# A change to a kernel

A Trainium2 kernel in raw Bass. Each change is traced through the code before it is run; then its result is given, and at the end why.

## The inputs

The reference program's inputs, by name, type and shape:

~~~text
x: float32 [32, 128, 128]
ctx_1024: float32 [32, 128, 128]
L0_attn_Wq: float32 [128, 1024]
L0_attn_Wk: float32 [128, 1024]
L0_attn_Wv: float32 [128, 1024]
L0_attn_Wo: float32 [1024, 128]
L0_attn_betas: float32 [1, 16, 1, 64]
L0_xattn_Wq: float32 [128, 128]
L0_xattn_Wk: float32 [128, 128]
L0_xattn_Wv: float32 [128, 128]
L0_ffn_Wg: float32 [128, 8]
L0_ffn_bg: float32 [8]
L0_ffn_W1: float32 [8, 128, 512]
L0_ffn_b1: float32 [8, 512]
L0_ffn_W2: float32 [8, 512, 128]
L0_ffn_b2: float32 [8, 128]
~~~

## The kernel

This version passes the check below. Parts that the changes do not touch are left out, as marked.

~~~python
from contextlib import ExitStack
import numpy as np
import concourse.bass as bass
from concourse import mybir
F32 = mybir.dt.float32
U32 = mybir.dt.uint32
ALU = mybir.AluOpType
ACT = mybir.ActivationFunctionType
X = mybir.AxisListType.X
P = 128
B = 32
D = 128
H = 16
SEG = 2
L = 64
DK = 64
C = 16
J = L // H
HF = C * DK
BANK = 512
EPS = 1e-5
SM_SCALE = 1.0 / np.sqrt(DK)
E = 8
HID = 512
FT = HID // P
G = 4
NG = B // G
NT = B + E - 1
def shape_constants():
    ident = np.eye(P, dtype=np.float32)
    tok = np.arange(P)
    head, seg = (tok % L) // J, tok // L
    same = head[:, None] == head[None, :]
    both = same.astype(np.float32)
    first = (same & (seg[:, None] == 0)).astype(np.float32)
    half = D // 2
    scale_vec = (np.arange(0, D, 2, dtype=np.float32) + np.float32(0.4 * D)) / np.float32(1.4 * D)
    pos = np.arange(P, dtype=np.float32)
    scale = scale_vec[None, :] ** (pos / np.float32(512.0))[:, None]
# ... lines 40 to 58 left out
CONST_AT = {}
# ... lines 60 to 66 left out
def run_steps(eng, step, n, peeled=1):
# ... lines 68 to 76 left out
def is_step(t, *values):
    return isinstance(t, int) and t in values
# ... lines 79 to 81 left out
def norm_dve(dve, stats, n, ready, sq_ready):
# ... lines 83 to 87 left out
    dve.tensor_tensor(var, col(2), col(5), ALU.add).then_inc(ready, 1)
# ... lines 89 to 91 left out
    dve.scalar_tensor_tensor(rstd, tmp, 0.25, tmp, ALU.mult, ALU.mult).then_inc(ready, 1)
    dve.wait_ge(ready, 2)
    dve.tensor_tensor(var, var, rstd, ALU.add).then_inc(ready, 1)
    dve.wait_ge(sq_ready, 1)
    dve.reciprocal(rstd, n["dev"][:, :]).then_inc(ready, 1)
    dve.wait_ge(ready, 4)
    dve.tensor_tensor(tmp, rstd, rstd, ALU.mult).then_inc(ready, 1)
    dve.wait_ge(ready, 5)
    dve.tensor_tensor(tmp, tmp, var, ALU.mult).then_inc(ready, 1)
    dve.wait_ge(ready, 6)
    dve.tensor_scalar(tmp, tmp, -0.5, 1.5, ALU.mult, ALU.add).then_inc(ready, 1)
# ... lines 103 to 109 stand in the diff
        def sem(name):
            return ctx.enter_context(nc.semaphore(name))
        def cst(name):
            return const[:, CONST_AT[name][0]:CONST_AT[name][1]]
        w_k, w_q, w_v = sb("w_k", [P, HF]), sb("w_q", [P, HF]), sb("w_v", [P, HF])
# ... lines 115 to 130 stand in the diff
        s_exp = sb("s_exp", [P, H, L])
        row_sum = sb("row_sum", [P, H])
        row_rec = sb("row_rec", [P, H])
        sq_sum = sb("sq_sum", [P, H])
# ... lines 135 to 158 stand in the diff
        sq_summed, sq_inv, sqn_ready = sem("sq_summed"), sem("sq_inv"), sem("sqn_ready")
        ps_turned, psT_evac = sem("ps_turned"), sem("psT_evac")
        mem_ready, mem_evac = sem("mem_ready"), sem("mem_evac")
        att_ready, att_evac = sem("att_ready"), sem("att_evac")
        out_ready, res_ready = sem("out_ready"), sem("res_ready")
        NLOAD = 6
        block = ctx.enter_context(nc.Block())
        @block.sync
        def _(sp):
            sp.dma_start(r_all[:, :, :], x.rearrange("b p d -> p b d")).then_inc(loaded, 16)
            sp.dma_start(const[:, :], consts).then_inc(loaded, 16)
            sp.dma_start(w_k[:, :], Wk).then_inc(loaded, 16)
# ... lines 171 to 213 stand in the diff
                    stage_x(t + 1, 1 - p)
                if two:
# ... lines 216 to 239 stand in the diff
                                           row_rec[:, s].unsqueeze(2).to_broadcast([P, 8, L]), ALU.mult).then_inc(p_ready, 1)
# ... lines 241 to 247 stand in the diff
                    last = pe.transpose(banks[g][:, i * P:(i + 1) * P], r_all[:, 4 * g + i, :], cst("ident"))
                last.then_inc(xt_ready, 1)
# ... lines 250 to 276 stand in the diff
                        pe.wait_ge(sqn_ready, t)
                    if f % 2 == 0:
                        pe.wait_ge(p_ready, 2 * u + f // 2 + 1)
# ... lines 280 to 392 stand in the diff
                            c = slice(8 * hh, 8 * hh + 8)
# ... lines 394 to 466 stand in the diff
                    dve.wait_ge(exp_cut, 2 * t + 1)
# ... lines 468 to 510 stand in the diff
                    for hh in range(2):
                        s = slice(8 * hh, 8 * hh + 8)
                        dve.wait_ge(exped, 2 * t + hh + 1)
                        dve.tensor_reduce(row_sum[:, s], s_exp[:, s, :], X, ALU.add).then_inc(row_summed, 1)
                        dve.wait_ge(row_summed, 2 * t + hh + 1)
                        dve.reciprocal(row_rec[:, s], row_sum[:, s]).then_inc(row_inv, 1)
# ... lines 517 to 533 stand in the diff
        def sb(name, shape):
            return ctx.enter_context(nc.sbuf_tensor(name, shape, F32))
        def sem(name):
            return ctx.enter_context(nc.semaphore(name))
        def cst(name):
            return const[:, CONST_AT[name][0]:CONST_AT[name][1]]
        def four(ap):
            return ap.unsqueeze(1).to_broadcast([P, G, P])
        wq, wk, wv = sb("r_wq", [P, D]), sb("r_wk", [P, D]), sb("r_wv", [P, D])
        wq_rot, wk_rot = sb("wq_rot", [P, D]), sb("wk_rot", [P, D])
# ... lines 544 to 554 left out
        bank = {n: ctx.enter_context(nc.psum_tensor(f"r_{n}", [P, BANK], F32)) for n in names}
# ... lines 556 to 562 left out
        v_done, v_evac = sem("v_done"), sem("rv_evac")
        scored, decayed = sem("r_scored"), sem("decayed")
# ... lines 565 to 567 left out
        def _(sp):
            sp.dma_start(wq[:, :], Wq).then_inc(w_loaded, 16)
            sp.dma_start(wk[:, :], Wk).then_inc(w_loaded, 16)
            sp.dma_start(wv[:, :], Wv).then_inc(w_loaded, 16)
            def step(half, p, one, two):
                t = 2 * half + p
                if one:
                    if not is_step(t, 0, 1):
                        sp.wait_ge(cx_turned, t - 1)
                    sp.dma_start(cx[p][:, :, :], ctx_in[bass.ds(G * t, G)].rearrange("b p d -> p b d")).then_inc(cx_loaded[p], 16)
# ... lines 578 to 587 left out
            def step(half, p, one, two):
                t = 2 * half + p
                if one:
                    pool.wait_ge(scaled, 4 * t + 2)
                    if not is_step(t, 0, 1):
                        pool.wait_ge(scored, t - 1)
                    pool.tensor_tensor(qh[p][:, :, :], q_cos[:, :, :], q_sin[:, :, :], ALU.add).then_inc(qh_ready, 1)
                    pool.wait_ge(scaled, 4 * t + 4)
                    pool.tensor_tensor(kh[p][:, :, :], k_cos[:, :, :], k_sin[:, :, :], ALU.add).then_inc(kh_ready, 1)
            run_steps(pool, step, NG)
        @block.tensor
        def _(pe):
            def step(half, p, one, two):
# ... lines 601 to 603 left out
                hq = half if p == 1 else half - 1
# ... lines 605 to 652 left out
            def step(half, p, one, two):
                t = 2 * half + p
                if one:
                    act.wait_ge(cx_turned, t + 1)
                    if not is_step(t, 0):
                        act.wait_ge(v_done, t)
                    act.activation(cxT[:, :, :], bank["cxt"][:, :].rearrange("p (g t) -> p g t", g=G), ACT.Copy).then_inc(cxT_evac, 1)
                    act.wait_ge(x1_turned, t + 1)
                    act.activation(x1T[:, :, :], bank["x1t"][:, :].rearrange("p (g t) -> p g t", g=G), ACT.Copy).then_inc(x1T_evac, 1)
                    act.wait_ge(v_done, t + 1)
                    if not is_step(t, 0, 1):
                        act.wait_ge(out_done, t - 1)
                    act.activation(vh[p][:, :, :], bank["x1t"][:, :].rearrange("p (g t) -> p g t", g=G), ACT.Copy).then_inc(v_evac, 1)
            run_steps(act, step, NG)
        @block.vector
        def _(dve):
            norm_dve(dve, stats, norm, dev_in, dev_out)
            dve.wait_ge(w_loaded, 48)
            for w, rot in ((wq, wq_rot), (wk, wk_rot)):
                pairs = w[:, :].rearrange("p (i two) -> p i two", two=2)
                turned = rot[:, :].rearrange("p (i two) -> p i two", two=2)
                dve.tensor_scalar(turned[:, :, 0:1], pairs[:, :, 1:2], -1.0, None, ALU.mult).then_inc(rot_ready, 1)
                dve.tensor_copy(turned[:, :, 1:2], pairs[:, :, 0:1]).then_inc(rot_ready, 1)
            def step(half, p, one, two):
# ... lines 677 to 692 left out
                    dve.tensor_tensor(sc[:, :, :], bank["score"][:, :].rearrange("p (g t) -> p g t", g=G), four(cst("decay")),
                                      ALU.mult).then_inc(decayed, 1)
# ... lines 695 to 702 left out
                if two:
                    dve.wait_ge(out_done, u + 1)
                    dve.wait_ge(x1_ready, u + 1)
                    rb = r_all[:, bass.ds(G * u, G), :]
# ... lines 707 to 714 left out
def gate_phase(nc, const, r_all, stats, top, place, tile_expert, w1b, Wg, bg, b1, sorted_x):
    with ExitStack() as ctx:
        def sb(name, shape):
            return ctx.enter_context(nc.sbuf_tensor(name, shape, F32))
        def sem(name):
            return ctx.enter_context(nc.semaphore(name))
        def cst(name):
            return const[:, CONST_AT[name][0]:CONST_AT[name][1]]
# ... lines 723 to 732 left out
        after, expert_f = sb("after", [P, NT, E - 1]), sb("expert_f", [P, NT])
# ... lines 734 to 741 left out
        done, exp_done = sem("gate_done"), sem("gate_exp")
# ... lines 743 to 778 left out
            def step(half, p, one, two):
                t = 2 * half + p
                if one:
                    act.wait_ge(x2_turned, t + 1)
                    if not is_step(t, 0, 1):
                        act.wait_ge(gated, t - 1)
                    act.activation(x2T[p][:, :, :], turn[p][:, :].rearrange("p (g t) -> p g t", g=G), ACT.Copy).then_inc(x2T_evac, 1)
# ... lines 786 to 790 left out
            def step(half, p, one, two):
                t = 2 * half + p
                if one:
                    pool.wait_ge(x2_ready, t + 1)
                    pool.tensor_copy(r_all[:, bass.ds(G * t, G), :], x2[p][:, :, :]).then_inc(x2_kept, 1)
# ... lines 796 to 891 left out
def expert_phase(nc, const, w1b, w2, b2r, tile_expert, sorted_x, sorted_y):
    with ExitStack() as ctx:
        def sb(name, shape):
            return ctx.enter_context(nc.sbuf_tensor(name, shape, F32))
        def sem(name):
            return ctx.enter_context(nc.semaphore(name))
        def two(name, shape):
            return [sb(f"{name}{i}", shape) for i in range(2)]
        def banks(name):
            return [ctx.enter_context(nc.psum_tensor(f"{name}{i}", [P, BANK], F32)) for i in range(2)]
        ident = const[:, CONST_AT["ident"][0]:CONST_AT["ident"][1]]
        xs = sb("xs", [P, NT + 1, D])
        x_cur, xT, w1_cur = two("e_x", [P, D]), two("e_xT", [P, P]), two("w1_cur", [P, HID + FT])
        hT, y = two("hT", [P, FT, P]), two("y", [P, D])
        turn_bank, y_bank = banks("e_turn"), banks("y_bank")
# ... lines 907 to 909 left out
        pad_done, x_staged, turned, xT_evac = sem("pad_done"), sem("e_x_staged"), sem("e_turned"), sem("e_xT_evac")
        w1_staged, hid, hid_done = sem("w1_staged"), sem("hid"), sem("hid_done")
        y_done, y_added = sem("y_done"), sem("y_added")
        stored = [sem(f"y_stored{i}") for i in range(2)]
# ... lines 914 to 923 left out
            def step(half, p, one, two):
                if two:
                    u, q = 2 * half + p - 1, 1 - p
                    sp.wait_ge(y_added, u + 1)
                    sp.dma_start(out_rows[:, bass.ds(u, 1), :].rearrange("p o d -> p (o d)"), y[q][:, :]).then_inc(stored[q], 16)
# ... lines 929 to 942 left out
            def step(half, p, one, two):
                if one:
                    stage(2 * half + p + 1, 1 - p)
# ... lines 946 to 981 left out
            def step(half, p, one, two):
                t = 2 * half + p
                if one:
                    for f in range(FT):
                        part = f // (FT // 2)
                        if f % (FT // 2) == 0:
                            act.wait_ge(hid, 2 * t + part + 1)
                        if f == 0 and not is_step(t, 0, 1):
                            act.wait_ge(y_done, t - 1)
                        act.activation(hT[p][:, f, :], h_bank[p][part][:, f * P:(f + 1) * P], ACT.Silu,
                                       bias=w1_cur[p][:, HID + f:HID + f + 1]).then_inc(hid_done, 1)
# ... lines 993 to 1020 left out
def finish_phase(nc, r_all, stats, top, place, sorted_y, out):
    with ExitStack() as ctx:
        def sb(name, shape):
            return ctx.enter_context(nc.sbuf_tensor(name, shape, F32))
        def sem(name):
            return ctx.enter_context(nc.semaphore(name))
# ... lines 1027 to 1031 left out
        stored = [sem(f"o_stored{i}") for i in range(2)]
        block = ctx.enter_context(nc.Block())
        @block.gpsimd
        def _(pool):
            for b in range(B):
                pool.indirect_dma_start(y_tok[:, b, :], None, sorted_y,
                                        bass.IndirectOffsetOnAxis(ap=place[:, b:b + 1], axis=0)).then_inc(gathered[b // G], 16)
        @block.sync
        def _(sp):
            for g in range(NG):
                sp.wait_ge(o_ready, g + 1)
                sp.dma_start(out[G * g:G * g + G].rearrange("b p d -> p b d"), o[g % 2][:, :, :]).then_inc(stored[g % 2], 16)
            for i in range(2):
                sp.wait_ge(stored[i], 16 * NG // 2)
# ... lines 1046 to 1049 left out
        def _(dve):
# ... lines 1051 to 1060 left out
            norm_dve(dve, stats, norm, dev_in, dev_out)
            for g in range(NG):
                if g >= 2:
                    dve.wait_ge(stored[g % 2], 16 * (g // 2))
                for i in range(G):
                    b = G * g + i
                    last = dve.tensor_scalar(o[g % 2][:, i, :], r_all[:, b, :], norm["mean"][:, b:b + 1], norm["rstd"][:, b:b + 1],
                                             ALU.subtract, ALU.mult)
                last.then_inc(o_ready, 1)
def build(nc, x, context, Wq, Wk, Wv, Wo, betas, xWq, xWk, xWv, Wg, bg, W1, b1, W2, b2, consts, out):
    with ExitStack() as ctx:
# ... lines 1072 to 1082 stand in the diff
        top = ctx.enter_context(nc.sbuf_tensor("top", [P, B], F32))
        place = ctx.enter_context(nc.sbuf_tensor("place", [P, B], U32))
        tile_expert = ctx.enter_context(nc.sbuf_tensor("tile_expert", [P, NT], U32))
        preload = ((sorted_x.rearrange("(t p) d -> p t d", p=P), None),
                   (w1b[:, :, 0:HID], W1.rearrange("e d h -> d e h")),
                   (w2[:, :, :, :], W2.rearrange("e (f p) d -> p e f d", p=P)),
                   (b2r[:, :, :], b2.rearrange("(o e) d -> o e d", o=1).to_broadcast([P, E, D])))
        retention_phase(nc, const, r_all, stats, context, xWq, xWk, xWv, preload)
        gate_phase(nc, const, r_all, stats, top, place, tile_expert, w1b, Wg, bg, b1, sorted_x)
        expert_phase(nc, const, w1b, w2, b2r, tile_expert, sorted_x, sorted_y)
# ... lines 1093 to 1114 left out
~~~

## The check

Each version is built for the chip and then run in the instruction-level simulator with its race detector on. The run must end, and the outputs must be finite and agree with the reference within bounds. A version can fail by a data race, a semaphore race, a deadlock, NaN or inf, wrong values, a read of memory that it has not written, or a refusal by the build. The simulator fills memory that was never written with NaN and refuses most reads of bytes that still belong to an earlier tile. The race detector takes semaphore waits and drains, with what follows from them, as order. Queue order serves between TensorE's matmuls and transposes, except in the row-tile case below; on another engine it does not order a compute instruction's write after an earlier compute instruction's read, whatever the distance. It also counts as data races, when nothing orders them, two engines on one PSUM bank and 32-partition quadrant, reads included; two matmuls from different row tiles of one tiling mode into one bank and quadrant; and two Pool instructions in which different Q7 cores both read or both write the same 16 partitions, the cores being counted from each operand's start partition. A wait on an engine's compute instruction covers its earlier compute instructions. Most reads of SBUF or PSUM bytes last written under another tensor's name are refused, padding included.

## Change 1, to the kernel above

~~~diff
--- before.py
+++ after.py
@@ -103,7 +103,7 @@
     dve.wait_ge(ready, 7)
     dve.tensor_tensor(rstd, rstd, tmp, ALU.mult).then_inc(ready, 1)
     dve.wait_ge(ready, 8)
-def attention_phase(nc, consts, const, r_all, stats, x, Wq, Wk, Wv, Wo, betas, scratch_qv, scratch_v):
+def attention_phase(nc, consts, const, r_all, stats, x, Wq, Wk, Wv, Wo, betas, scratch_qv, scratch_z):
     with ExitStack() as ctx:
         def sb(name, shape):
             return ctx.enter_context(nc.sbuf_tensor(name, shape, F32))
@@ -115,16 +115,15 @@
         w_o = sb("w_o", [P, C // 2, D])
         xT = sb("xT", [P, B + 1, P])
         x_cur = [sb(f"x_cur{i}", [P, P]) for i in range(2)]
-        gate = sb("gate", [P, DK])
-        ungate = sb("ungate", [P, DK])
+        gate = sb("gate", [L, DK])
+        ungate = sb("ungate", [P, H, DK])
         qk_tok = sb("qk_tok", [P, C, 2 * DK])
         e_qk = sb("e_qk", [P, C, 2 * DK])
-        v_tok = sb("v_tok", [P, C, DK])
-        qv_out = sb("qv_out", [P, C, 3 * DK])
-        v_un = sb("v_un", [P, C, DK])
+        qv_out = sb("qv_out", [P, C, 2 * DK])
         k_sum = sb("k_sum", [P, DK])
-        z = sb("z", [P, 2, DK])
-        zg = sb("zg", [P, 2, DK])
+        z = sb("z", [L, 2, DK])
+        zg = sb("zg", [L, 2, DK])
+        zg_all = sb("zg_all", [P, H, 2, DK])
         qT = sb("qT", [DK, P, C])
         kT = sb("kT", [DK, P, C])
         s_max = sb("s_max", [P, H])
@@ -135,24 +134,24 @@
         sq_rec = sb("sq_rec", [P, H])
         ps = sb("ps", [P, H, 2 * DK])
         psT = sb("psT", [P, H, P])
-        pos_qv = [sb(f"pos_qv{i}", [P, H, 3 * DK]) for i in range(2)]
-        lhs = [sb(f"lhs{i}", [P, SEG, H, DK]) for i in range(2)]
+        pos_qv = [sb(f"pos_qv{i}", [P, H, 2 * DK]) for i in range(2)]
+        lhs = sb("lhs", [P, SEG, H, DK])
         attT = sb("attT", [P, C // 2, P])
         banks = [ctx.enter_context(nc.psum_tensor(f"bank{i}", [P, BANK], F32)) for i in range(8)]
         proj_bank, turn_bank, score_bank, mix_bank = banks[0:2], banks[2:4], banks[4:6], banks[6:8]
+        qk_bank = turn_bank + score_bank
         loaded = sem("loaded")
         beta_loaded = sem("beta_loaded")
         xt_ready, xt_evac = sem("xt_ready"), sem("xt_evac")
         tanh_ready, gate_ready = sem("tanh_ready"), sem("gate_ready")
-        x_pad, v_pad, x_staged = sem("x_pad"), sem("v_pad"), sem("x_staged")
+        x_pad, x_staged = sem("x_pad"), sem("x_staged")
         k_proj, q_proj, v_proj = sem("k_proj"), sem("q_proj"), sem("v_proj")
         k_evac, q_evac, v_evac = sem("k_evac"), sem("q_evac"), sem("v_evac")
         exp_cut, sk_ready, sq_ready, k_summed = sem("exp_cut"), sem("sk_ready"), sem("sq_ready"), sem("k_summed")
         zc_ready, z_rec, z_ready = sem("zc_ready"), sem("z_rec"), sem("z_ready")
-        vboth_ready, vfirst_ready, vun_ready = sem("vboth_ready"), sem("vfirst_ready"), sem("vun_ready")
-        stored_qv, stored_v = sem("stored_qv"), sem("stored_v")
+        stored_qv, stored_z, z_loaded = sem("stored_qv"), sem("stored_z"), sem("z_loaded")
         qv_loaded = [sem(f"qv_loaded{i}") for i in range(2)]
-        v_loaded = [sem(f"v_loaded{i}") for i in range(2)]
+        v_ready = sem("v_ready")
         turned, qT_evac, kT_evac = sem("turned"), sem("qT_evac"), sem("kT_evac")
         scored, maxed, shifted, exped = sem("scored"), sem("maxed"), sem("shifted"), sem("exped")
         row_summed, row_inv, p_ready = sem("row_summed"), sem("row_inv"), sem("p_ready")
@@ -171,43 +170,38 @@
             sp.dma_start(w_q[:, :], Wq).then_inc(loaded, 16)
             sp.dma_start(w_v[:, :], Wv).then_inc(loaded, 16)
             sp.dma_start(w_o[:, :, :], Wo.rearrange("(c p) m -> p c m", p=P)).then_inc(loaded, 16)
-            stored = 0
             def step(half, p, one, two):
                 if not one:
                     return
                 t = 2 * half + p
                 sp.wait_ge(sq_ready, t + 1)
-                sp.wait_ge(vboth_ready, t + 1)
-                sp.wait_ge(vfirst_ready, t + 1)
-                for n, w in ((0, 3 * DK), (1, 2 * DK)):
-                    sp.dma_start(scratch_qv[bass.ds(t, 1), n * L:(n + 1) * L, :, 0:w].rearrange("o p c e -> (o p) c e"),
-                                 qv_out[n * L:(n + 1) * L, :, 0:w]).then_inc(stored_qv, 16)
-                sp.wait_ge(vun_ready, t + 1)
-                sp.dma_start(scratch_v[bass.ds(t, 1)].rearrange("o p c e -> (o p) c e"), v_un[:, :, :]).then_inc(stored_v, 16)
-                sp.wait_ge(stored_qv, 32 * (t + 1))
-                for n, w in ((0, 3 * DK), (1, 2 * DK)):
-                    src = scratch_qv[bass.ds(t, 1), n * L:(n + 1) * L, :, 0:w]
-                    sp.dma_start(pos_qv[p][n * L:(n + 1) * L, :, 0:w],
+                sp.dma_start(scratch_qv[bass.ds(t, 1)].rearrange("o p c e -> (o p) c e"), qv_out[:, :, :]).then_inc(stored_qv, 16)
+                sp.wait_ge(stored_qv, 16 * (t + 1))
+                for n in range(SEG):
+                    src = scratch_qv[bass.ds(t, 1), n * L:(n + 1) * L]
+                    sp.dma_start(pos_qv[p][n * L:(n + 1) * L, :, :],
                                  src.rearrange("o (h j) c e -> (o j c) h e", j=J)).then_inc(qv_loaded[p], 16)
-                sp.wait_ge(stored_v, 16 * (t + 1))
-                for n in range(SEG):
-                    src = scratch_v[bass.ds(t, 1), n * L:(n + 1) * L]
-                    sp.dma_start(lhs[p][0:L, 1 - n, :, :], src.rearrange("o (h j) c e -> (o j c) h e", j=J)).then_inc(v_loaded[p], 16)
+                sp.wait_ge(z_ready, t + 1)
+                sp.dma_start(scratch_z[bass.ds(t, 1)].rearrange("o h n v -> (o h) n v"), zg[0:L:J, :, :]).then_inc(stored_z, 16)
+                if two:
+                    sp.wait_ge(mem_evac, 4 * t)
+                sp.wait_ge(stored_z, 16 * (t + 1))
+                sp.dma_start(zg_all[L:, :, :, :], scratch_z[bass.ds(t, 1)].to_broadcast([L, H, 2, DK])).then_inc(z_loaded, 16)
             run_steps(sp, step, B)
         @block.gpsimd
         def _(pool):
-            for n in range(SEG):
-                for j in range(J):
-                    a = n * L + j
-                    pool.dma_start(gate[a:a + L - J + 1:J, :], betas.rearrange("o h q v -> (o h q) v")).then_inc(beta_loaded, 16)
+            for j in range(J):
+                pool.dma_start(gate[j:L:J, :], betas.rearrange("o h q v -> (o h) (q v)")).then_inc(beta_loaded, 16)
+            pool.dma_start(ungate[:, :, :], betas.rearrange("o h q v -> (o q) h v").to_broadcast([P, H, DK])).then_inc(beta_loaded, 16)
             def stage_x(t, p):
-                if not (isinstance(t, int) and t < 2):
+                if not is_step(t, 0, 1):
                     pool.wait_ge(v_proj, 2 * (t - 1))
                 pool.tensor_copy(x_cur[p][:, :], xT[:, bass.ds(t, 1), :].rearrange("p o c -> p (o c)")).then_inc(x_staged, 1)
             pool.memset(xT[:, B:B + 1, :], 0.0).then_inc(x_pad, 1)
             pool.wait_ge(x_pad, 1)
             pool.wait_ge(xt_evac, B // 4)
             stage_x(0, 0)
+            pool.wait_ge(gate_ready, 2)
             def step(half, p, one, two):
                 t = 2 * half + p
                 if one:
@@ -216,24 +210,21 @@
                     q = 1 - p
                     u = t - 1
                     pool.wait_ge(sq_inv, t)
-                    if not (isinstance(u, int) and u == 0):
+                    if not is_step(u, 0):
                         pool.wait_ge(ps_turned, 4 * u)
                     pool.tensor_tensor(ps[:, :, DK:], pos_qv[q][:, :, 0:DK],
                                        sq_rec[:, :].unsqueeze(2).to_broadcast([P, H, DK]), ALU.mult).then_inc(sqn_ready, 1)
-                if one:
-                    pool.wait_ge(v_evac, 2 * (t + 1))
-                    pool.wait_ge(gate_ready, 2)
-                    if not (isinstance(t, int) and t == 0):
-                        pool.wait_ge(stored_v, 16 * t)
-                        pool.wait_ge(stored_qv, 32 * t)
-                    pool.tensor_tensor(v_un[:, :, :], v_tok[:, :, :],
-                                       ungate[:, :].unsqueeze(1).to_broadcast([P, C, DK]), ALU.mult).then_inc(vun_ready, 1)
-                    pool.wait_ge(z_ready, t + 1)
-                    pool.tensor_tensor(qv_out[0:L, :, 2 * DK:], v_tok[0:L, :, :],
-                                       zg[0:L, 1, :].unsqueeze(1).to_broadcast([L, C, DK]), ALU.mult).then_inc(vfirst_ready, 1)
+                    if not is_step(u, 0):
+                        pool.wait_ge(att_ready, 4 * u)
+                    pool.wait_ge(sqn_ready, t)
+                    for n in range(SEG):
+                        s = slice(n * L, (n + 1) * L)
+                        pool.tensor_tensor(lhs[0:L, n, :, :], pos_qv[q][s, :, DK:], ungate[s, :, :], ALU.mult).then_inc(v_ready, 1)
+                        pool.wait_ge(v_ready, 2 * u + n + 1)
+                if one:
                     for hh in range(2):
                         pool.wait_ge(row_inv, 2 * t + hh + 1)
-                        if hh == 0 and not (isinstance(t, int) and t == 0):
+                        if hh == 0 and not is_step(t, 0):
                             pool.wait_ge(ps_turned, 4 * t)
                         s = slice(8 * hh, 8 * hh + 8)
                         pool.tensor_tensor(ps[:, s, 0:DK], s_exp[:, s, :],
@@ -241,7 +232,6 @@
             run_steps(pool, step, B)
         @block.tensor
         def _(pe):
-            pe.wait_ge(v_pad, 2)
             pe.wait_ge(loaded, 16 * NLOAD)
             for g in range(B // 4):
                 for i in range(4):
@@ -250,27 +240,32 @@
             def step(half, p, one, two):
                 t = 2 * half + p
                 u = t - 1
-                first = isinstance(t, int) and t == 0
-                second = isinstance(t, int) and t == 1
-                if one:
-                    xt_b = x_cur[p][:, :]
-                    pe.wait_ge(x_staged, t + 1)
-                    def project(w, hh, done):
-                        pe.matmul(proj_bank[hh][:, :], xt_b, w[:, hh * BANK:(hh + 1) * BANK],
-                                  start=True, stop=True).then_inc(done, 1)
-                    if not first:
-                        pe.wait_ge(v_evac, 2 * t - 1)
-                    project(w_k, 0, k_proj)
-                    if not first and not second:
-                        pe.wait_ge(res_ready, t - 1)
-                    project(w_k, 1, k_proj)
-                    for hh in range(2):
-                        pe.wait_ge(k_evac, 2 * t + hh + 1)
-                        project(w_q, hh, q_proj)
+                q = 1 - p
+                hq = half if p == 1 else half - 1
+                def project(w, hh, done):
+                    pe.matmul(proj_bank[hh][:, :], x_cur[p][:, :], w[:, hh * BANK:(hh + 1) * BANK],
+                              start=True, stop=True).then_inc(done, 1)
+                def turn_qk(f):
+                    if f >= 2:
+                        if not is_step(t, 0):
+                            pe.wait_ge(shifted, 2 * t - 3 + f)
+                    elif is_step(t, 1):
+                        pe.wait_ge(qT_evac, f + 1)
+                        pe.wait_ge(kT_evac, f + 1)
+                    elif not is_step(t, 0):
+                        pe.wait_ge(psT_evac, 4 * t - 5 + f)
+                    if f == 0:
+                        pe.wait_ge(k_evac, 2 * t + 2)
+                        pe.wait_ge(q_evac, 2 * t + 2)
+                    for i in range(4):
+                        last = pe.transpose(qk_bank[f][:, i * P:(i + 1) * P], qk_tok[:, 4 * f + i, :], cst("ident"))
+                    last.then_inc(turned, 1)
                 def turn_ps(f):
-                    if f < 2:
-                        pe.wait_ge(qT_evac, 4 * u + 3 + f)
-                        pe.wait_ge(kT_evac, 4 * u + 3 + f)
+                    if f >= 2:
+                        pe.wait_ge(psT_evac, 4 * u + f - 1)
+                    elif one:
+                        pe.wait_ge(qT_evac, 4 * t + f + 1)
+                        pe.wait_ge(kT_evac, 4 * t + f + 1)
                     else:
                         pe.wait_ge(psT_evac, 4 * u + f - 1)
                     if f == 0:
@@ -280,113 +275,122 @@
                     for i in range(4):
                         last = pe.transpose(turn_bank[f % 2][:, i * P:(i + 1) * P], ps[:, 4 * f + i, :], cst("ident"))
                     last.then_inc(ps_turned, 1)
-                def turn_qk(f):
-                    if f < 2:
-                        if two:
-                            pe.wait_ge(psT_evac, 4 * u + 3 + f)
+                def remember(f):
+                    if f == 0:
+                        pe.wait_ge(qv_loaded[q], 32 * (hq + 1))
+                        if not is_step(u, 0):
+                            pe.wait_ge(res_ready, u)
+                    elif f == 1:
+                        if not is_step(u, 0):
+                            pe.wait_ge(att_evac, 4 * u)
                     else:
-                        pe.wait_ge(qT_evac, 4 * t + f - 1)
-                        pe.wait_ge(kT_evac, 4 * t + f - 1)
-                    if f == 0:
-                        pe.wait_ge(k_evac, 2 * t + 2)
-                        pe.wait_ge(q_evac, 2 * t + 2)
+                        pe.wait_ge(mem_evac, 4 * u + f - 1)
                     for i in range(4):
-                        last = pe.transpose(turn_bank[f % 2][:, i * P:(i + 1) * P], qk_tok[:, 4 * f + i, :], cst("ident"))
-                    last.then_inc(turned, 1)
+                        for n, k in ((0, P), (1, L)):
+                            at = (2 * i + n) * DK
+                            last = pe.matmul(mix_bank[f % 2][DK:, at:at + DK], pos_qv[q][0:k, 4 * f + i, 0:DK],
+                                             pos_qv[q][0:k, 4 * f + i, DK:], start=True, stop=True)
+                    last.then_inc(mem_ready, 1)
+                def score(hh):
+                    if hh == 0:
+                        pe.wait_ge(qT_evac, 4 * t + 4)
+                        pe.wait_ge(kT_evac, 4 * t + 4)
+                    for i in range(8):
+                        if i == 0:
+                            tok = J * 8 * hh
+                            pe.matmul(score_bank[hh][:, 0:L], qT[:, tok:tok + 2 * J, :], kT[:, tok:tok + J, :],
+                                      start=True, stop=True)
+                        for n in range(1 if i == 0 else 0, SEG):
+                            tok = n * L + J * (8 * hh + i)
+                            last = pe.matmul(score_bank[hh][n * L:(n + 1) * L, i * L:(i + 1) * L],
+                                             qT[:, tok:tok + J, :], kT[:, tok:tok + J, :], start=True, stop=True)
+                    last.then_inc(scored, 1)
                 def attend(f):
                     n, hh = f // 2, f % 2
                     if f == 0:
-                        pe.wait_ge(v_loaded[q], 32 * (hq + 1))
+                        pe.wait_ge(v_ready, 2 * t)
                         pe.wait_ge(psT_evac, 4 * u + 4)
                         pe.wait_ge(mem_evac, 4 * u + 4)
                     if f >= 2:
                         pe.wait_ge(att_evac, 4 * u + f - 1)
                     for i in range(8):
                         h = 8 * hh + i
-                        last = pe.matmul(mix_bank[f % 2][0:DK, i * L:(i + 1) * L], lhs[q][:, 1 - n, h, :],
+                        last = pe.matmul(mix_bank[f % 2][0:DK, i * L:(i + 1) * L], lhs[:, n, h, :],
                                          psT[:, h, n * L:(n + 1) * L], start=True, stop=True)
                     last.then_inc(att_ready, 1)
-                q = 1 - p
-                hq = half if p == 1 else half - 1
-                if two:
-                    turn_ps(0)
-                    turn_ps(1)
-                if one:
+                if one:
+                    pe.wait_ge(x_staged, t + 1)
+                    if not is_step(t, 0):
+                        pe.wait_ge(z_rec, t)
+                    project(w_k, 0, k_proj)
+                    if not is_step(t, 0):
+                        pe.wait_ge(v_evac, 2 * t)
+                    project(w_k, 1, k_proj)
+                    for hh in range(2):
+                        pe.wait_ge(k_evac, 2 * t + hh + 1)
+                        project(w_q, hh, q_proj)
                     for hh in range(2):
                         pe.wait_ge(q_evac, 2 * t + hh + 1)
                         project(w_v, hh, v_proj)
+                    for f in range(4):
+                        turn_qk(f)
                     pe.wait_ge(k_summed, t + 1)
-                    if not first:
-                        pe.wait_ge(shifted, 2 * t - 1)
-                    pe.matmul(score_bank[0][:, 0:DK], cst("both"), k_sum[:, :], start=True, stop=True)
-                    pe.matmul(score_bank[0][:, DK:2 * DK], cst("first"), k_sum[:, :], start=True, stop=True).then_inc(zc_ready, 1)
-                if two:
+                    pe.wait_ge(v_evac, 2 * t + 1)
+                    pe.matmul(proj_bank[0][:, 0:DK], cst("both"), k_sum[:, :], start=True, stop=True)
+                    pe.matmul(proj_bank[0][:, DK:2 * DK], cst("first"), k_sum[:, :], start=True, stop=True).then_inc(zc_ready, 1)
+                if two:
+                    turn_ps(0)
+                    turn_ps(1)
+                    remember(0)
+                    remember(1)
                     turn_ps(2)
                     turn_ps(3)
-                    pe.wait_ge(qv_loaded[q], 32 * (hq + 1))
+                if one:
+                    score(0)
+                if two:
+                    remember(2)
+                    remember(3)
+                if one:
+                    score(1)
+                if two:
                     for f in range(4):
-                        if f < 2:
-                            if not second:
-                                pe.wait_ge(att_evac, 4 * (u - 1) + 3 + f)
-                        else:
-                            pe.wait_ge(mem_evac, 4 * u + f - 1)
-                        for i in range(4):
-                            last = pe.matmul(mix_bank[f % 2][DK:, i * P:(i + 1) * P], pos_qv[q][:, 4 * f + i, 0:DK],
-                                             pos_qv[q][:, 4 * f + i, DK:], start=True, stop=True)
-                        last.then_inc(mem_ready, 1)
-                for f in (0, 2):
-                    if one:
-                        turn_qk(f)
-                        turn_qk(f + 1)
-                    if two:
                         attend(f)
-                        attend(f + 1)
-                if one:
-                    pe.wait_ge(qT_evac, 4 * t + 4)
-                    pe.wait_ge(kT_evac, 4 * t + 4)
-                    for hh in range(2):
-                        if hh == 0:
-                            pe.wait_ge(z_rec, t + 1)
-                        elif not first:
-                            pe.wait_ge(shifted, 2 * t)
-                        for i in range(8):
-                            if i == 0:
-                                tok = J * 8 * hh
-                                pe.matmul(score_bank[hh][:, 0:L], qT[:, tok:tok + 2 * J, :], kT[:, tok:tok + J, :],
-                                          start=True, stop=True)
-                            for n in range(1 if i == 0 else 0, SEG):
-                                tok = n * L + J * (8 * hh + i)
-                                last = pe.matmul(score_bank[hh][n * L:(n + 1) * L, i * L:(i + 1) * L],
-                                                 qT[:, tok:tok + J, :], kT[:, tok:tok + J, :], start=True, stop=True)
-                        last.then_inc(scored, 1)
-                if two:
                     pe.wait_ge(att_evac, 4 * u + 4)
-                    if one:
-                        pe.wait_ge(v_evac, 2 * t + 2)
-                    else:
-                        pe.wait_ge(res_ready, t - 1)
                     for c in range(C // 2):
-                        last = pe.matmul(proj_bank[1][:, 0:D], attT[:, c, :], w_o[:, c, :], start=(c == 0), stop=(c == C // 2 - 1))
+                        last = pe.matmul(mix_bank[0][:, 0:D], attT[:, c, :], w_o[:, c, :], start=(c == 0), stop=(c == C // 2 - 1))
                     last.then_inc(out_ready, 1)
             run_steps(pe, step, B)
         @block.scalar
         def _(act):
-            act.wait_ge(beta_loaded, 16 * SEG * J)
+            act.wait_ge(beta_loaded, 16 * (J + 1))
             act.activation(gate[:, :], gate[:, :], ACT.Tanh, scale=0.5).then_inc(tanh_ready, 1)
+            act.activation(ungate[:, :, :], ungate[:, :, :], ACT.Tanh, scale=0.5).then_inc(tanh_ready, 1)
             for g in range(B // 4):
                 act.wait_ge(xt_ready, g + 1)
                 act.activation(xT[:, 4 * g:4 * g + 4, :], banks[g][:, :].rearrange("p (b c) -> p b c", b=4), ACT.Copy).then_inc(xt_evac, 1)
             def step(half, p, one, two):
                 t = 2 * half + p
                 u = t - 1
-                first = isinstance(t, int) and t == 0
-                second = isinstance(t, int) and t == 1
+                def evac_att(f):
+                    n, hh = f // 2, f % 2
+                    act.wait_ge(att_ready, 4 * u + f + 1)
+                    if f == 0 and not is_step(u, 0):
+                        act.wait_ge(out_ready, u)
+                    at = n * L + hh * 32
+                    src = mix_bank[f % 2][0:DK, :].rearrange("p (t c two) -> p two c t", c=C // 2, two=2)
+                    for odd in range(2):
+                        last = act.activation(attT[odd * DK:(odd + 1) * DK, :, at:at + 32], src[:, odd, :, :], ACT.Copy)
+                    last.then_inc(att_evac, 1)
+                def exp_scores(hh):
+                    act.wait_ge(shifted, 2 * t + hh + 1)
+                    s = slice(8 * hh, 8 * hh + 8)
+                    act.activation(s_exp[:, s, :], s_exp[:, s, :], ACT.Exp, scale=float(SM_SCALE)).then_inc(exped, 1)
                 if one:
                     for slot, proj, evac in ((1, k_proj, k_evac), (0, q_proj, q_evac)):
                         s = slice(slot * DK, (slot + 1) * DK)
                         for hh in range(2):
                             act.wait_ge(proj, 2 * t + hh + 1)
-                            if hh == 0 and slot == 1 and not first:
+                            if hh == 0 and slot == 1 and not is_step(t, 0):
                                 act.wait_ge(turned, 4 * t)
                                 act.wait_ge(sq_ready, t)
                                 act.wait_ge(k_summed, t)
@@ -394,73 +398,70 @@
                             bank = proj_bank[hh][:, :].rearrange("p (c k) -> p c k", c=8)
                             act.activation(e_qk[:, c, s], bank, ACT.Exp)
                             act.activation(qk_tok[:, c, s], bank, ACT.Copy).then_inc(evac, 1)
-                def evac_ps(f):
-                    act.wait_ge(ps_turned, 4 * u + f + 1)
-                    if f == 0 and not second:
-                        act.wait_ge(att_ready, 4 * u)
-                    act.activation(psT[:, 4 * f:4 * f + 4, :], turn_bank[f % 2][:, :].rearrange("p (h s) -> p h s", h=4),
-                                   ACT.Copy).then_inc(psT_evac, 1)
-                def evac_q(f):
-                    act.wait_ge(turned, 4 * t + f + 1)
-                    if f == 0 and not first:
-                        act.wait_ge(scored, 2 * t)
-                    act.activation(qT[:, :, 4 * f:4 * f + 4],
-                                   turn_bank[f % 2][0:DK, :].rearrange("p (c s) -> p s c", c=4), ACT.Copy).then_inc(qT_evac, 1)
-                def evac_att(f):
-                    n, hh = f // 2, f % 2
-                    act.wait_ge(att_ready, 4 * u + f + 1)
-                    if f == 0 and not second:
-                        act.wait_ge(out_ready, u)
-                    at = n * L + hh * 32
-                    src = mix_bank[f % 2][0:DK, :].rearrange("p (t c two) -> p two c t", c=C // 2, two=2)
-                    for odd in range(2):
-                        last = act.activation(attT[odd * DK:(odd + 1) * DK, :, at:at + 32], src[:, odd, :, :], ACT.Copy)
-                    last.then_inc(att_evac, 1)
-                if two:
-                    evac_ps(0)
-                    evac_ps(1)
-                if one:
                     for hh in range(2):
                         act.wait_ge(v_proj, 2 * t + hh + 1)
-                        if hh == 0 and not first:
-                            act.wait_ge(vboth_ready, t)
-                            act.wait_ge(vfirst_ready, t)
-                            act.wait_ge(vun_ready, t)
-                        act.activation(v_tok[:, 8 * hh:8 * hh + 8, :], proj_bank[hh][:, :].rearrange("p (c k) -> p c k", c=8),
+                        if hh == 0 and not is_step(t, 0):
+                            act.wait_ge(stored_qv, 16 * t)
+                        act.activation(qv_out[:, 8 * hh:8 * hh + 8, DK:], proj_bank[hh][:, :].rearrange("p (c k) -> p c k", c=8),
                                        ACT.Copy).then_inc(v_evac, 1)
-                if two:
-                    evac_ps(2)
-                    evac_ps(3)
-                    q = 1 - p
                     for f in range(4):
-                        act.wait_ge(mem_ready, 4 * u + f + 1)
-                        act.activation(lhs[q][DK:, :, 4 * f:4 * f + 4, :].rearrange("p n h k -> p h n k"),
-                                       mix_bank[f % 2][DK:, :].rearrange("p (h n k) -> p h n k", n=SEG, h=4), ACT.Copy).then_inc(mem_evac, 1)
-                for f in (0, 2):
-                    if one:
-                        evac_q(f)
-                        evac_q(f + 1)
-                    if two:
+                        act.wait_ge(turned, 4 * t + f + 1)
+                        if f == 0 and not is_step(t, 0):
+                            act.wait_ge(scored, 2 * t)
+                        act.activation(qT[:, :, 4 * f:4 * f + 4],
+                                       qk_bank[f][0:DK, :].rearrange("p (c s) -> p s c", c=4), ACT.Copy).then_inc(qT_evac, 1)
+                if two:
+                    for f in range(4):
+                        act.wait_ge(ps_turned, 4 * u + f + 1)
+                        if f == 0 and not is_step(u, 0):
+                            act.wait_ge(att_ready, 4 * u)
+                        act.activation(psT[:, 4 * f:4 * f + 4, :], turn_bank[f % 2][:, :].rearrange("p (h s) -> p h s", h=4),
+                                       ACT.Copy).then_inc(psT_evac, 1)
+                if one:
+                    exp_scores(0)
+                if two:
+                    evac_att(0)
+                if one:
+                    exp_scores(1)
+                if two:
+                    for f in range(1, 4):
                         evac_att(f)
-                        evac_att(f + 1)
-                if one:
-                    for hh in range(2):
-                        act.wait_ge(shifted, 2 * t + hh + 1)
-                        s = slice(8 * hh, 8 * hh + 8)
-                        act.activation(s_exp[:, s, :], s_exp[:, s, :], ACT.Exp, scale=float(SM_SCALE)).then_inc(exped, 1)
             run_steps(act, step, B)
         @block.vector
         def _(dve):
-            for i in range(2):
-                dve.memset(pos_qv[i][L:, :, 2 * DK:], 0.0).then_inc(v_pad, 1)
-            dve.wait_ge(tanh_ready, 1)
-            dve.tensor_scalar(ungate[:, :], gate[:, :], -0.5, 0.5, ALU.mult, ALU.add).then_inc(gate_ready, 1)
-            dve.wait_ge(gate_ready, 1)
+            dve.wait_ge(tanh_ready, 2)
+            dve.tensor_scalar(ungate[:, :, :], ungate[:, :, :], -0.5, 0.5, ALU.mult, ALU.add).then_inc(gate_ready, 1)
             dve.tensor_scalar(gate[:, :], gate[:, :], 0.5, 0.5, ALU.mult, ALU.add).then_inc(gate_ready, 1)
+            dve.wait_ge(gate_ready, 2)
             def step(half, p, one, two):
                 t = 2 * half + p
                 u = t - 1
-                first = isinstance(t, int) and t == 0
+                q = 1 - p
+                hq = half if p == 1 else half - 1
+                def evac_k(f):
+                    dve.wait_ge(turned, 4 * t + f + 1)
+                    if f == 0 and not is_step(t, 0):
+                        dve.wait_ge(scored, 2 * t)
+                    dve.tensor_copy(kT[:, :, 4 * f:4 * f + 4],
+                                    qk_bank[f][DK:, :].rearrange("p (c s) -> p s c", c=4)).then_inc(kT_evac, 1)
+                def evac_memory(f):
+                    dve.wait_ge(mem_ready, 4 * u + f + 1)
+                    if f == 0:
+                        dve.wait_ge(z_loaded, 16 * t)
+                        if not is_step(u, 0):
+                            dve.wait_ge(att_ready, 4 * u)
+                    for n in range(SEG):
+                        s = slice(4 * f, 4 * f + 4)
+                        bank = mix_bank[f % 2][DK:, :].rearrange("p (h n k) -> p h n k", n=SEG, h=4)
+                        last = dve.tensor_tensor(lhs[DK:, 1 - n, s, :], bank[:, :, n, :], zg_all[L:, s, n, :], ALU.mult)
+                    last.then_inc(mem_evac, 1)
+                if two:
+                    dve.wait_ge(qv_loaded[q], 32 * (hq + 1))
+                    if not is_step(u, 0):
+                        dve.wait_ge(sqn_ready, u)
+                    dve.tensor_reduce(sq_sum[:, :], pos_qv[q][:, :, 0:DK], X, ALU.add).then_inc(sq_summed, 1)
+                    dve.wait_ge(sq_summed, t)
+                    dve.reciprocal(sq_rec[:, :], sq_sum[:, :]).then_inc(sq_inv, 1)
                 if one:
                     dve.wait_ge(k_evac, 2 * t + 2)
                     dve.tensor_scalar(e_qk[:, :, DK:], e_qk[:, :, DK:], 1.0, None, ALU.min).then_inc(exp_cut, 1)
@@ -468,43 +469,45 @@
                     dve.scalar_tensor_tensor(e_qk[:, :, DK:], qk_tok[:, :, DK:], 1.0, e_qk[:, :, DK:],
                                              ALU.add, ALU.max).then_inc(sk_ready, 1)
                     dve.wait_ge(sk_ready, t + 1)
-                    if not first:
+                    if not is_step(t, 0):
                         dve.wait_ge(zc_ready, t)
                     dve.tensor_reduce(k_sum[:, :], e_qk[:, :, DK:].rearrange("p c k -> p k c"), X, ALU.add).then_inc(k_summed, 1)
+                    evac_k(0)
+                    evac_k(1)
                     dve.wait_ge(q_evac, 2 * t + 2)
                     dve.tensor_scalar(e_qk[:, :, 0:DK], e_qk[:, :, 0:DK], 1.0, None, ALU.min).then_inc(exp_cut, 1)
                     dve.wait_ge(exp_cut, 2 * t + 2)
-                    if not first:
-                        dve.wait_ge(stored_qv, 32 * t)
+                    if not is_step(t, 0):
+                        dve.wait_ge(stored_qv, 16 * t)
+                    dve.wait_ge(v_evac, 2 * t + 2)
                     dve.scalar_tensor_tensor(qv_out[:, :, 0:DK], qk_tok[:, :, 0:DK], 1.0, e_qk[:, :, 0:DK],
                                              ALU.add, ALU.max).then_inc(sq_ready, 1)
+                    evac_k(2)
+                    evac_k(3)
+                if two:
+                    evac_memory(0)
+                    evac_memory(1)
+                if one:
                     dve.wait_ge(zc_ready, t + 1)
-                    if not first:
+                    if not is_step(t, 0):
                         dve.wait_ge(z_ready, t)
-                    dve.reciprocal(z[:, :, :], score_bank[0][:, 0:2 * DK].rearrange("p (a k) -> p a k", a=2)).then_inc(z_rec, 1)
+                    dve.reciprocal(z[:, :, :], proj_bank[0][0:L, 0:2 * DK].rearrange("p (a k) -> p a k", a=2)).then_inc(z_rec, 1)
                     dve.wait_ge(z_rec, t + 1)
-                    if not first:
-                        dve.wait_ge(vfirst_ready, t)
-                        dve.wait_ge(vboth_ready, t)
-                    dve.tensor_tensor(zg[:, :, :], z[:, :, :], gate[:, :].unsqueeze(1).to_broadcast([P, 2, DK]),
+                    if not is_step(t, 0):
+                        dve.wait_ge(stored_z, 16 * t)
+                    dve.tensor_tensor(zg[:, :, :], z[:, :, :], gate[:, :].unsqueeze(1).to_broadcast([L, 2, DK]),
                                       ALU.mult).then_inc(z_ready, 1)
-                    dve.wait_ge(z_ready, t + 1)
-                    dve.wait_ge(v_evac, 2 * t + 2)
-                    dve.tensor_tensor(qv_out[:, :, DK:2 * DK], v_tok[:, :, :],
-                                      zg[:, 0, :].unsqueeze(1).to_broadcast([P, C, DK]), ALU.mult).then_inc(vboth_ready, 1)
-                    for f in range(4):
-                        dve.wait_ge(turned, 4 * t + f + 1)
-                        if f == 0 and not first:
-                            dve.wait_ge(scored, 2 * t)
-                        dve.tensor_copy(kT[:, :, 4 * f:4 * f + 4],
-                                        turn_bank[f % 2][DK:, :].rearrange("p (c s) -> p s c", c=4)).then_inc(kT_evac, 1)
+                if two:
+                    evac_memory(2)
+                    evac_memory(3)
+                if one:
                     for hh in range(2):
                         s = slice(8 * hh, 8 * hh + 8)
                         bank = score_bank[hh][:, :].rearrange("p (h t) -> p h t", h=8)
                         dve.wait_ge(scored, 2 * t + hh + 1)
                         dve.tensor_reduce(s_max[:, s], bank, X, ALU.max).then_inc(maxed, 1)
                         dve.wait_ge(maxed, 2 * t + hh + 1)
-                        if not first:
+                        if not is_step(t, 0):
                             dve.wait_ge(p_ready, 2 * t - 1 + hh)
                         dve.tensor_tensor(s_exp[:, s, :], bank, s_max[:, s].unsqueeze(2).to_broadcast([P, 8, L]),
                                           ALU.subtract).then_inc(shifted, 1)
@@ -517,17 +520,10 @@
                 if two:
                     dve.wait_ge(out_ready, t)
                     rb = r_all[:, bass.ds(u, 1), :].rearrange("p o d -> p (o d)")
-                    dve.tensor_tensor(rb, proj_bank[1][:, 0:D], rb, ALU.add).then_inc(res_ready, 1)
+                    dve.tensor_tensor(rb, mix_bank[0][:, 0:D], rb, ALU.add).then_inc(res_ready, 1)
                     dve.wait_ge(res_ready, t)
                     dve.wait_ge(loaded, 16 * NLOAD)
                     dve.bn_stats(stats[:, bass.ds(u, 1), :].rearrange("p o d -> p (o d)"), rb)
-                if one:
-                    dve.wait_ge(qv_loaded[p], 32 * (half + 1))
-                    if not first:
-                        dve.wait_ge(sqn_ready, t)
-                    dve.tensor_reduce(sq_sum[:, :], pos_qv[p][:, :, 0:DK], X, ALU.add).then_inc(sq_summed, 1)
-                    dve.wait_ge(sq_summed, t + 1)
-                    dve.reciprocal(sq_rec[:, :], sq_sum[:, :]).then_inc(sq_inv, 1)
             run_steps(dve, step, B)
 def retention_phase(nc, const, r_all, stats, ctx_in, Wq, Wk, Wv, preload):
     with ExitStack() as ctx:
@@ -1072,11 +1068,11 @@
         const = ctx.enter_context(nc.sbuf_tensor("const", [P, NCONST], F32))
         r_all = ctx.enter_context(nc.sbuf_tensor("r_all", [P, B, D], F32))
         stats = ctx.enter_context(nc.sbuf_tensor("stats", [P, B, 6], F32))
-        scratch_qv = nc.dram_tensor("scratch_qv", (B, P, C, 3 * DK), F32, kind="Internal").ap()
-        scratch_v = nc.dram_tensor("scratch_v", (B, P, C, DK), F32, kind="Internal").ap()
+        scratch_qv = nc.dram_tensor("scratch_qv", (B, P, C, 2 * DK), F32, kind="Internal").ap()
+        scratch_z = nc.dram_tensor("scratch_z", (B, H, 2, DK), F32, kind="Internal").ap()
         sorted_x = nc.dram_tensor("sorted_x", (NT * P, D), F32, kind="Internal").ap()
         sorted_y = nc.dram_tensor("sorted_y", (NT * P, D), F32, kind="Internal").ap()
-        attention_phase(nc, consts, const, r_all, stats, x, Wq, Wk, Wv, Wo, betas, scratch_qv, scratch_v)
+        attention_phase(nc, consts, const, r_all, stats, x, Wq, Wk, Wv, Wo, betas, scratch_qv, scratch_z)
         w1b = ctx.enter_context(nc.sbuf_tensor("w1b", [P, E, HID + FT], F32))
         w2 = ctx.enter_context(nc.sbuf_tensor("w2", [P, E, FT, D], F32))
         b2r = ctx.enter_context(nc.sbuf_tensor("b2r", [P, E, D], F32))
~~~

### Trace

1. Hunks in order.
 - Signature and SBUF: `scratch_v` becomes `scratch_z`. `gate`, `z` and `zg` shrink to L rows. `ungate` becomes [P,H,DK] and `zg_all` is new. `v_tok` and `v_un` go. `qv_out` and `pos_qv` lose DK per head, and `lhs` becomes a single buffer.
 - PSUM and semaphores: `qk_bank` = banks 2..5. `v_ready`, `stored_z` and `z_loaded` are new. `v_pad`, `vboth_ready`, `vfirst_ready`, `vun_ready`, `stored_v` and `v_loaded` go.
 - SP: one qv store, two qv loads, a z store and a broadcast z load.
 - Pool: `lhs[0:L]` is computed from `pos_qv`.
 - PE: reordered. z sums go to proj_bank[0], the out product to mix_bank[0], and memory is split into K=128 and K=64 products.
 - ACT: v goes straight to `qv_out`. Memory evacuation moves to DVE.
 - DVE: `evac_k`, `evac_memory`, and the sq reduction moved one step later.
 - build: scratch shapes.

2. Is the algebra kept? Before, v was multiplied by `zg` per token row. Token row = n*64 + 4*head + j, and `both` and `first` give every row of one head the same sum, so the factor depends only on (head, v column). It commutes with the sum over positions. `zg[0:L:J]` takes rows 0,4,..,60, one per head, [16,2,64], matching `scratch_z`. `to_broadcast([L, H, 2, DK])` fills `zg_all[L:]`. Column 1 (`first`) formerly needed zero rows in segment 1; now K=L=64 rows of `pos_qv` serve. The removed pads therefore leave no reader.

3. Indices of `lhs`. Old: v of segment n at 1-n, memory n at n, attend reads 1-n. New: v at n, memory n at `1 - n`, attend reads n. Segment 0 gets memory 1 (`first`) and segment 1 gets memory 0, as before. `at = (2 * i + n) * DK` agrees with "p (h n k)", and 8*64 = 512 columns are all written. `ungate` = 0.5 - 0.5*tanh, per head h along the free dim, and `pos_qv[q][s, h]` is position-major in the same h. Values hold.

4. Set-up. `gate[j:L:J]` takes 16 rows in 4 DMAs, ungate 1: `16 * (J + 1)` = 80. The rearrange "(o q) h v" merges two dims of size 1 that are not neighbours. Old lines already merge a size-1 `o` with `j c` across `h`, so size-1 strides are tolerated there. DVE waits `tanh_ready` 2; Pool waits `gate_ready` 2 before reading ungate. SBUF: ungate +960 and zg_all +2048 floats against at least 7168 removed, so it shrinks.

5. New operands. Pool writes `lhs[0:L, n]` from partitions 64.. when n=1; both inputs start at 64. Cores are counted per operand start, so core 0 reads 64-79, which core 4 reads in the full-width ps instruction. Is that ordered? `pool.wait_ge(sqn_ready, t)` stands before the pair, covering it and stage_x, and `pool.wait_ge(v_ready, 2 * u + n + 1)` stands after each. At t=1: values 1, 2. Both neighbours are fenced. `evac_memory` takes one PSUM input and one SBUF input at partition 64, shape [64,4,64], on DVE, which is allowed; the Trainium skill's PSUM page forbids only two PSUM inputs.

6. WAR on single `lhs`. Item u: Pool and DVE wait `att_ready` 4u, the last attend of u-1. PE attends after `v_ready` 2t = 2u+2 and `mem_evac` 4u+4. Closed both ways.

7. `pos_qv[p]` overwritten at step t, holding item t-2. SP waits `sq_ready` t+1. The reduce of t-2 ran in DVE step t-1, then sqn (DVE waits `sqn_ready` t-1). The Pool v products come after sqn; are they covered? PE step t-1 attend waits `v_ready` 2(t-1), then PE issues k_proj(t), ACT k_evac, DVE sq_ready. That chain also covers PE's own remember reads. For t=2: v_ready 2. Closed.

8. `qv_out`: ACT waits `stored_qv` 16t, DVE likewise. DVE waits `v_evac` 2t+2 before sq_ready, so the store sees both halves. `zg_all`: SP reloads after `mem_evac` 4t and DVE reads after `z_loaded` 16t, with one load in flight. `zg` waits `stored_z` 16t; `z` waits `z_ready` t.

9. PSUM proj banks: k0 waits `z_rec` t, k1 `v_evac` 2t, q `k_evac`, v `q_evac`, and the z sums `v_evac` 2t+1. DVE reads only rows 0:L after zc_ready.

10. qk banks. Bank 2 before turn_qk(0): t=1 waits evac 1 on both engines; t=2 waits `psT_evac` 3 (item 0, f=2); t=31 waits 119 = 4*29+3. f=1 gives one more. f=2,3 wait `shifted` 2t-1 and 2t, the last readers of the score banks. ACT reads rows 0:64 and DVE 64:128, different quadrants. turn_ps(0) waits qT/kT 4t+1; at t=32, `psT_evac` 4u-1 = 123 = item 30's f=2. score waits 4t+4 on both.

11. Mix banks. remember(0) waits `res_ready` u, the DVE read of the out product; remember(1) waits `att_evac` 4u; f=2,3 wait `mem_evac` 4u+1 and 4u+2. attend(2) and attend(3) wait att_evac 4u+1 and 4u+2. The out product waits att_evac 4u+4, with mem_evac 4u+4 waited earlier. K=128 and K=64 products both start at row 0, so no two different row tiles of one mode meet. Every group starts and stops alone, so bit clearing costs nothing.

12. Same-engine DVE reuse: `sq_sum` rewritten after the previous reciprocal read it. `sqn_ready` u follows Pool's wait on `sq_inv` u, so it is ordered. `s_max`: scored(t) follows turn_qk(3)'s shifted 2t wait. `row_sum`: p_ready follows row_inv. `k_sum` waits zc_ready t.

13. Other data: `psT` waits att_ready 4u, `attT` out_ready u, and `qT`, `kT` scored 2t. `ps` right half waits ps_turned 4u, left half 4t. `s_exp` shift waits p_ready 2t-1+hh.

14. Deadlock, t=1. DVE needs qv_loaded(0): SP has it from sq_ready 1. ACT v needs stored_qv 16: done. PE reaches turn_qk(2) with shifted 1 and (3) with 2 from DVE step 0. evac_k(0..3) need only turned and precede evac_memory, so score(0) is not blocked. evac_memory(0) needs mem_ready 1, reached after turn_ps(1) with sqn_ready 1 and p_ready. z_loaded 16 needs z_ready 1 only. remember(2) needs mem_evac 1, given before DVE waits zc_ready 2, already signalled by PE. evac_memory(2) needs remember(2) after score(0): fine. score(1) follows mem_evac 2. exp_scores(1) stands behind evac_att(0), which needs attend(0): v_ready 2, psT 4, mem_evac 4, all reached before DVE waits exped. SP's mem_evac 4 arrives in DVE step 1. Middle trips repeat this shifted by 4 and 2.

15. Last step, t=32: SP returns with z_loaded 512 issued after mem_evac 124. DVE runs reduce, evac_memory 0..3, residual. PE runs turn_ps, remember, attend, out. No wait looks for an item 32. `hq` gives 32*16 = 512 for q=1, item 31, matching its 16 loads of two DMAs.

16. Weighing: no unordered pair, missing increment or changed value was found. The riskiest new access is Pool's shifted write of `lhs[0:L, 1]` from partitions 64.., fenced by the `sqn_ready` and `v_ready` waits. The refill of `pos_qv` comes next, closed by PE's `pe.wait_ge(v_ready, 2 * t)`. Small doubts remain about the size-1 rearrange and lines left out. The forecast is a pass.

Verdict before the run: it passes the check (chance of passing: 86 in 100).

### Result

The version passed the check.

## Why change 1 passed

A near version failed with a data race:

~~~text
RaceCondition: Serialization hazard (Pool instruction with Q7 core 4 reading SBUF partitions 64-79 then Pool instruction with Q7 core 0 reading SBUF partitions 64-79): the earlier instruction is Pool instruction #16 and engine Pool is only synchronized with Pool instructions through #11 when the current instruction issues; two Q7 cores both reading, or both writing, the same 16 SBUF partitions at the same time can corrupt data and hang the Pool engine (seen on trn2 hardware). Make the Pool engine wait for the earlier instruction's completion before it issues the current one.
Earlier instruction:
[cut]
~~~

From that version to this one:

~~~diff
--- before.py
+++ after.py
@@ -175,5 +175,4 @@
                     return
                 t = 2 * half + p
-                sp.wait_ge(v_evac, 2 * t + 2)
                 sp.wait_ge(sq_ready, t + 1)
                 sp.dma_start(scratch_qv[bass.ds(t, 1)].rearrange("o p c e -> (o p) c e"), qv_out[:, :, :]).then_inc(stored_qv, 16)
@@ -206,4 +205,6 @@
             def step(half, p, one, two):
                 t = 2 * half + p
+                if one:
+                    stage_x(t + 1, 1 - p)
                 if two:
                     q = 1 - p
@@ -216,9 +217,10 @@
                     if not is_step(u, 0):
                         pool.wait_ge(att_ready, 4 * u)
+                    pool.wait_ge(sqn_ready, t)
                     for n in range(SEG):
                         s = slice(n * L, (n + 1) * L)
                         pool.tensor_tensor(lhs[0:L, n, :, :], pos_qv[q][s, :, DK:], ungate[s, :, :], ALU.mult).then_inc(v_ready, 1)
-                if one:
-                    stage_x(t + 1, 1 - p)
+                        pool.wait_ge(v_ready, 2 * u + n + 1)
+                if one:
                     for hh in range(2):
                         pool.wait_ge(row_inv, 2 * t + hh + 1)
@@ -478,4 +480,5 @@
                     if not is_step(t, 0):
                         dve.wait_ge(stored_qv, 16 * t)
+                    dve.wait_ge(v_evac, 2 * t + 2)
                     dve.scalar_tensor_tensor(qv_out[:, :, 0:DK], qk_tok[:, :, 0:DK], 1.0, e_qk[:, :, 0:DK],
                                              ALU.add, ALU.max).then_inc(sq_ready, 1)
~~~

The delicate place is Pool's product for segment 1. `pos_qv[q][s, :, DK:]` and `ungate[s, :, :]` start at partition 64, so core 0 reads partitions 64-79. A full-width Pool operand has core 4 read them.

The near version put no wait that covers the full-width `ps` product between it and this one; only the `att_ready` wait, skipped for item 0, and the n=0 product stood there. Its message reports core 4 reading 64-79, then core 0, with Pool synchronized only through #11 while the earlier instruction is #16. The pair is likely the `sq_rec` product and the n=1 product. Another full-width Pool read just before is not excluded, since the ids are not mapped to lines.

Here `pool.wait_ge(sqn_ready, t)` precedes the pair and covers that product and everything earlier on Pool. That includes `stage_x(t + 1, 1 - p)`, now moved ahead. `pool.wait_ge(v_ready, 2 * u + n + 1)` orders the opposite direction, core 0 before core 4 in the following full-width instructions.

The deciding rule has two parts, both in the check's description: cores counted from each operand's start, and a wait or an explicit drain needed between two Pool instructions in which different cores both read or both write the same 16 partitions; the message, too, asks for a wait. The Trainium skill's GPSIMD page adds that consecutive Pool instructions are no barrier between cores. Dropping only one of the two kinds of wait was not run.

On a chip. No chip run of this version is shown, and a pass in the simulator leaves that open.

The trace in hindsight. The forecast was right. Step 5 decided it: it saw the shifted start, named cores 0 and 4 on 64-79, and tested both directions against `sqn_ready` and `v_ready`. One clause of step 14 is false: `evac_k(0..3)` do not need only `turned`. From t=1 on `evac_k(0)` also waits `scored` 2t, and `evac_k(2)` and `evac_k(3)` stand behind DVE's waits on `q_evac`, `stored_qv` and `v_evac`. At t=1 `scored` 2 comes from step 0 and none of the others waits on `evac_memory`, so the conclusion holds. Recounted and agreeing: 7168 floats removed, `psT_evac` 3, 119 and 123, `z_loaded` 512 after `mem_evac` 124, and `qv_loaded` 512. Steps 14 and 15 rest partly on `run_steps`, whose body is left out. Step 4 excused the "(o q) h v" rearrange by analogy; the pass settles that the build accepts it, and settles step 16's doubts for the simulator only.

To carry over. When a Pool instruction starts an operand at a partition other than its neighbours' operands do, count the Q7 cores from each start and look for a Pool wait on completion or an explicit drain both before and after it.
